# A change to a kernel

A Trainium2 kernel in Tile for eight cores. Each change is traced through the code before it is run; then its result is given, and at the end why.

## The inputs

From the reference program:

~~~python
kernel_name = 'mk_seq_preln_d1_jaxref_r8_ee266e'
~~~

The reference program's inputs, by name, type and shape, before any split over the cores:

~~~text
L0_attn_x: bfloat16 [16, 256, 256]
L0_attn_w_q_down: bfloat16 [192, 256]
L0_attn_q_norm_w: bfloat16 [192]
L0_attn_w_q_nope: bfloat16 [2048, 192]
L0_attn_w_q_rope: bfloat16 [1024, 192]
L0_attn_w_kv_down: bfloat16 [64, 256]
L0_attn_kv_norm_w: bfloat16 [64]
L0_attn_w_k_nope: bfloat16 [2048, 64]
L0_attn_w_v_up: bfloat16 [2048, 64]
L0_attn_w_k_rope: bfloat16 [64, 256]
L0_attn_w_o: bfloat16 [256, 2048]
L0_ffn_up_kernel: bfloat16 [256, 1024]
L0_ffn_up_bias: bfloat16 [1024]
L0_ffn_down_kernel: bfloat16 [1024, 256]
L0_ffn_down_bias: bfloat16 [256]
~~~

## The kernel

This version passes the check below.

~~~python
from contextlib import ExitStack
import numpy as np
import ml_dtypes
import concourse.bass as bass
import concourse.tile as tile
from concourse import mybir
from concourse.kernels.custom_comms.mesh import tile_mesh_allgather_device
ALL = ("core_a", "core_b", "hbm")
GROUPS = [list(range(8))]
F32 = mybir.dt.float32
BF = mybir.dt.bfloat16
I32 = mybir.dt.int32
U16 = mybir.dt.uint16
AF = mybir.ActivationFunctionType
OP = mybir.AluOpType
AX = mybir.AxisListType
SHIFT = 55.0
SCALE = 192.0 ** -0.5
def input_shard_spec():
    return {
        "L0_attn_x": (ALL, None, None),
        "L0_attn_w_v_up": (ALL, None),
        "L0_attn_w_o": (None, ALL),
        "L0_ffn_up_kernel": (None, ALL),
        "L0_ffn_down_kernel": (ALL, None),
    }
def _tables():
    inv = 1.0 / 10000.0 ** (np.arange(0, 64, 2, dtype=np.float32) / 64.0)
    fr = np.arange(256, dtype=np.float32)[:, None] * inv[None, :]
    cos, sin = np.cos(fr), np.sin(fr)
    q = np.stack([np.tile(cos.T, (4, 1)), np.tile(sin.T, (4, 1))], axis=1)
    k = np.stack([cos.reshape(2, 128, 32), sin.reshape(2, 128, 32)], axis=0)
    k = k.transpose(2, 1, 0, 3)
    k = np.ascontiguousarray(k).astype(np.float32).reshape(128, 128)
    first = np.concatenate([np.eye(128).astype(ml_dtypes.bfloat16).view(np.float32), k], axis=1)
    return np.ascontiguousarray(first), q.astype(ml_dtypes.bfloat16)
def kernel(tc, ins, outs):
    nc = tc.nc
    out = outs[0]
    x = ins["L0_attn_x"]
    cst_np, qtab_np = _tables()
    cst_d = nc.inline_tensor(cst_np, name="cst")
    qtab_d = nc.inline_tensor(qtab_np, name="qtab")
    with (
        tc.sbuf_pool(name="const", bufs=1) as cp,
        tc.sbuf_pool(name="work", bufs=2) as wk,
        ExitStack() as stack,
    ):
        early = ExitStack()
        banks = [early.enter_context(tc.psum_pool(name=f"bank{i}", bufs=1)) for i in range(8)]
        def C(shape, dt, name):
            return cp.tile(shape, dt, name=name)
        def bank(i, shape, dt, name):
            return banks[i].tile(shape, dt, name=name, tag="p")
        def psm(shape, dt, name):
            return pools["m"].tile(shape, dt, name=name, tag="m")
        def pso(shape, dt, name):
            return pools["o"].tile(shape, dt, name=name, tag="o")
        pools = {}
        cst = C([128, 192], F32, "cst")
        ident = cst[:, 0:64].bitcast(BF)
        ktab = cst[:, 64:192].rearrange("p (t c d) -> p t c d", t=2, c=2)
        x_sb = C([128, 4, 256], BF, "x_sb")
        natq = C([96, 2, 256], BF, "natq")
        natk = C([128, 256], BF, "natk")
        wqp = C([128, 3104], BF, "wq")
        wq = wqp[:, 0:3072].rearrange("p (h e q) -> p h e q", h=8, e=2)
        wk_ = C([128, 8, 2, 64], BF, "wk_")
        wr = C([128, 8, 192], BF, "wr")
        qtab = C([128, 2, 256], BF, "qtab_sb")
        nw = C([128, 256], BF, "nw")
        upb = C([8, 128], BF, "upb")
        upw = C([128, 2, 128], BF, "upw")
        dnw = C([128, 256], BF, "dnw")
        wv = C([128, 2, 64], BF, "wv")
        wo = C([128, 2, 256], BF, "wo")
        dbias = C([128, 256], BF, "dbias")
        def row(name, n):
            return ins[name][:].rearrange("(a b) -> a b", a=1).broadcast_to([128, n])
        xr = x[:, :, :].rearrange("b (s p) h -> p (b s) h", p=128)
        nc.sync.dma_start(out=x_sb[:, 0:2, :], in_=xr[:, 0:2, :])
        nc.scalar.dma_start(out=cst[:], in_=cst_d[:, :])
        nc.sync.dma_start(out=natq[:], in_=ins["L0_attn_w_q_down"][:, :].rearrange("(a p) h -> p a h", p=96))
        nc.sync.dma_start(out=natk[0:64, :], in_=ins["L0_attn_w_kv_down"][:, :])
        nc.sync.dma_start(out=natk[64:128, :], in_=ins["L0_attn_w_k_rope"][:, :])
        nc.sync.dma_start(out=wr[:], in_=ins["L0_attn_w_q_rope"][:, :].rearrange("(r j) q -> r j q", j=8))
        nc.sync.dma_start(out=x_sb[:, 2:4, :], in_=xr[:, 2:4, :])
        nc.sync.dma_start(out=wq, in_=ins["L0_attn_w_q_nope"][:, :].rearrange("(h p e) q -> p h e q", p=128, e=2))
        nc.sync.dma_start(out=wk_[:], in_=ins["L0_attn_w_k_nope"][:, :].rearrange("(h p e) q -> p h e q", p=128, e=2))
        nc.gpsimd.dma_start(out=nw[:, 0:192], in_=row("L0_attn_q_norm_w", 192))
        nc.gpsimd.dma_start(out=nw[:, 192:256], in_=row("L0_attn_kv_norm_w", 64))
        nc.gpsimd.dma_start(out=dnw[:], in_=ins["L0_ffn_down_kernel"][:, :])
        nc.gpsimd.dma_start(out=upw[:], in_=ins["L0_ffn_up_kernel"][:, :].rearrange("(k p) f -> p k f", p=128))
        nc.sync.dma_start(out=qtab[:], in_=qtab_d[:, :, :])
        nc.sync.dma_start(out=wo[:], in_=ins["L0_attn_w_o"][:, :].rearrange("(k p) v -> p k v", p=128))
        nc.sync.dma_start(out=wv[:], in_=ins["L0_attn_w_v_up"][:, :].rearrange("(h v) l -> v h l", v=128))
        nc.sync.dma_start(out=upb[:], in_=ins["L0_ffn_up_bias"][:].rearrange("(a b) -> a b", a=8))
        nc.sync.dma_start(out=dbias[:], in_=row("L0_ffn_down_bias", 256))
        nshift = C([128, 1], F32, "nshift")
        eps5 = C([128, 1], F32, "eps5")
        eps6 = C([128, 1], F32, "eps6")
        nhalf = C([128, 4], F32, "nhalf")
        kt_tok = C([128, 4, 129], BF, "kt_tok")
        st = C([128, 4, 6], F32, "st")
        mv = C([128, 4, 2], F32, "mv")
        rs1 = C([128, 4], F32, "rs1")
        xn = C([128, 4, 256], BF, "xn")
        xnT = C([128, 2, 512], BF, "xnT")
        cqT = C([96, 2, 512], BF, "cqT")
        Kp = C([128, 512], BF, "Kp")
        ss = C([128, 4, 2], F32, "ss")
        rr = C([128, 4, 2], F32, "rr")
        wT = C([128, 2, 320], BF, "wT")
        junk = C([128, 256], BF, "junk")
        R = C([96, 2, 2, 16, 4, 8], BF, "R")
        M = C([96, 2, 1024], BF, "M")
        vcol = C([128, 8], F32, "vcol")
        pack = C([128, 768], BF, "pack")
        pall = C([128, 8, 768], BF, "pall")
        Qps, abs_, t1s, t3s = [], [], [], []
        for b in range(2):
            Qps.append(C([128, 4, 4, 256], BF, f"Qp{b}"))
            abs_.append(C([128, 2, 4, 256], BF, f"ab{b}"))
            t1s.append(C([128, 4, 256], BF, f"t1{b}"))
            t3s.append(C([128, 4, 256], BF, f"t3{b}"))
        def rsqrt_cols(dst, src, n, eps):
            nc.gpsimd.tensor_scalar(dst, src, eps, None, op0=OP.add)
            nc.gpsimd.tensor_tensor(dst, dst, nhalf[:, 0:n], op=OP.pow)
        def rsqrt_act(dst, src, n, eps):
            lt = wk.tile([128, n], F32, name="lt")
            nc.scalar.activation(lt[:], src, AF.Ln, bias=(eps5 if eps == 1e-5 else eps6)[:], scale=1.0)
            nc.scalar.activation(dst, lt[:], AF.Exp, scale=-0.5)
        def ln1_stats(b, parts=(0, 1)):
            for i in parts:
                t = 2 * b + i
                nc.vector.bn_stats(st[:, t, :], x_sb[:, t, :])
                nc.vector.bn_aggr(mv[:, t, :], st[:, t, :])
        def ln1_apply(b):
            rsqrt_act(rs1[:, 2 * b:2 * b + 2], mv[:, 2 * b:2 * b + 2, 1], 2, 1e-5)
            for t in (2 * b, 2 * b + 1):
                nc.vector.tensor_scalar(xn[:, t, :], x_sb[:, t, :], mv[:, t, 0:1], rs1[:, t:t + 1], op0=OP.subtract, op1=OP.mult)
        def down_weights():
            for kk in range(2):
                p = bank(1 + kk, [128, 320], BF, "wTp")
                cs = slice(kk * 128, kk * 128 + 128)
                for a in range(2):
                    nc.tensor.transpose(p[:, a * 96:a * 96 + 96], natq[:, a, cs], ident[0:96, 0:96])
                nc.tensor.transpose(p[:, 192:320], natk[:, cs], ident)
                nc.scalar.copy(wT[:, kk, :], p[:])
        def x_transposed(b):
            p = bank(4, [128, 2, 256], BF, "xnTp")
            for i in range(2):
                for kk in range(2):
                    nc.tensor.transpose(p[:, kk, i * 128:i * 128 + 128], xn[:, 2 * b + i, kk * 128:kk * 128 + 128], ident)
            nc.vector.tensor_copy(xnT[:, :, b * 256:b * 256 + 256], p[:])
        def proj_mm(b, bk):
            prs = [bank(bk[i], [128, 256], F32, "pr")[:] for i in range(2)]
            pk = bank(bk[2], [128, 2, 64], F32, "prk")
            for i in range(2):
                t = 2 * b + i
                for kk in range(2):
                    nc.tensor.matmul(prs[i], lhsT=xnT[:, kk, t * 128:t * 128 + 128], rhs=wT[:, kk, 0:256], start=(kk == 0), stop=(kk == 1))
            for i in range(2):
                t = 2 * b + i
                for kk in range(2):
                    nc.tensor.matmul(pk[:, i, :], lhsT=xnT[:, kk, t * 128:t * 128 + 128], rhs=wT[:, kk, 256:320], start=(kk == 0), stop=(kk == 1))
            return prs, pk
        def proj_norm(b, prs):
            for i in range(2):
                t = 2 * b + i
                nc.scalar.activation(junk[:, 0:192], prs[i][:, 0:192], AF.Square, scale=192.0 ** -0.5, accum_out=ss[:, t, 0:1])
                nc.scalar.activation(junk[:, 192:256], prs[i][:, 192:256], AF.Square, scale=0.125, accum_out=ss[:, t, 1:2])
            s2 = ss[:, 2 * b:2 * b + 2, :].rearrange("p t c -> p (t c)")
            r2 = rr[:, 2 * b:2 * b + 2, :].rearrange("p t c -> p (t c)")
            rsqrt_act(r2, s2, 4, 1e-6)
        def rope_k(b, pk):
            m1 = wk.tile([128, 2, 2, 32], F32, name="m1")
            m2 = wk.tile([128, 2, 2, 32], F32, name="m2")
            for i in range(2):
                prk = pk[:, i, :].rearrange("p (a d) -> p a d", a=2)
                cosb = ktab[:, i, 0:1, :].broadcast_to([128, 2, 32])
                sinb = ktab[:, i, 1:2, :].broadcast_to([128, 2, 32])
                nc.vector.tensor_tensor(m1[:, i], prk, cosb, op=OP.mult)
                nc.vector.tensor_tensor(m2[:, i], prk, sinb, op=OP.mult)
            kk_ = kt_tok[:, 2 * b:2 * b + 2, :]
            nc.gpsimd.tensor_tensor(kk_[:, :, 0:32], m1[:, :, 0, :], m2[:, :, 1, :], op=OP.subtract)
            nc.gpsimd.tensor_tensor(kk_[:, :, 32:64], m1[:, :, 1, :], m2[:, :, 0, :], op=OP.add)
        cqs = [C([128, 192], BF, f"cq{t}") for t in range(4)]
        def latents_q(b, prs):
            for i in range(2):
                nc.vector.scalar_tensor_tensor(cqs[2 * b + i][:], prs[i][:, 0:192], rr[:, 2 * b + i, 0:1], nw[:, 0:192], op0=OP.mult, op1=OP.mult)
        def latents_qT(b, p2):
            for i in range(2):
                for c in range(2):
                    nc.tensor.transpose(p2[:, c, i * 128:i * 128 + 128], cqs[2 * b + i][:, c * 96:c * 96 + 96], ident)
            nc.vector.tensor_copy(cqT[:, :, b * 256:b * 256 + 256], p2[:])
        def latents_kv(b, prs):
            for i in range(2):
                t = 2 * b + i
                nc.vector.scalar_tensor_tensor(kt_tok[:, t, 64:128], prs[i][:, 192:256], rr[:, t, 1:2], nw[:, 192:256], op0=OP.mult, op1=OP.mult)
        def keys(b, p3):
            for i in range(2):
                nc.tensor.transpose(p3[:, i * 128:i * 128 + 128], kt_tok[:, 2 * b + i, 0:128], ident)
            nc.scalar.copy(Kp[:, b * 256:b * 256 + 256], p3[:])
        def rope_weights_mm(c, bk):
            pb = bank(bk, [96, 8, 128], BF, "pb")
            for j in range(8):
                nc.tensor.transpose(pb[:, j, :], wr[:, j, c * 96:c * 96 + 96], ident)
            return pb
        def rope_weights_out(c, a, pb, copy):
            sv = pb[:].rearrange("p j (h a d) -> p a h d j", h=16, a=2)
            copy(R[:, c, a], sv[:, a])
        def absorbed_weights(c, bk):
            pa = [bank(i, [128, 512], F32, "pa") for i in bk]
            for J in range(8):
                for e in range(2):
                    for h2 in range(2):
                        ps = slice(64 * h2, 64 * h2 + 64)
                        o = J * 384 + e * 192 + c * 96
                        nc.tensor.matmul(pa[h2][:, J * 64:J * 64 + 64], lhsT=wqp[ps, o:o + 128], rhs=wk_[ps, J, e, :], start=(e == 0), stop=(e == 1))
            Mv = M[:, c, :].rearrange("p (j h l) -> p j h l", j=8, h=2)
            for h2 in range(2):
                nc.scalar.copy(Mv[:, :, h2, :], pa[h2][0:96, :].rearrange("p (j l) -> p j l", j=8))
        def rope_mm(b, g, dst):
            bs = slice(b * 256, b * 256 + 256)
            for a in range(2):
                for c in range(2):
                    l = R[:, c, a, 4 * g:4 * g + 4].rearrange("p h d j -> p (h d j)")
                    nc.tensor.matmul(dst[:, a, :], lhsT=l, rhs=cqT[:, c, bs], start=(c == 0), stop=(c == 1))
            return dst
        def rope_out(b, g, dst):
            nc.scalar.copy(abs_[b][:, :, g, :], dst)
        def rope_rot(b, g2, eng=None):
            gs = slice(2 * g2, 2 * g2 + 2)
            A, B = abs_[b][:, 0, gs, :], abs_[b][:, 1, gs, :]
            t1, t3 = t1s[b], t3s[b]
            cosb = qtab[:, 0:1, :].broadcast_to([128, 2, 256])
            sinb = qtab[:, 1:2, :].broadcast_to([128, 2, 256])
            t2 = wk.tile([128, 2, 256], BF, name="t2")
            t4 = wk.tile([128, 2, 256], BF, name="t4")
            Q = Qps[b]
            first = b == 0 and g2 == 0
            eng = eng or nc.vector
            def place(a, e, ta, tb, op):
                for h4 in range(4):
                    ps = slice(32 * h4, 32 * h4 + 32)
                    dst = Q[32 * a:32 * a + 32, h4, gs, :]
                    if first:
                        (nc.gpsimd if h4 == 3 else nc.vector).tensor_tensor(dst, ta[ps, gs], tb[ps], op=op)
                    else:
                        if h4 == 0:
                            e.tensor_tensor(ta[:, gs], ta[:, gs], tb[:], op=op)
                        (nc.gpsimd if h4 % 2 else nc.sync).dma_start(out=dst, in_=ta[ps, gs])
            nc.vector.tensor_tensor(t1[:, gs], A, cosb, op=OP.mult)
            nc.vector.tensor_tensor(t2[:], B, sinb, op=OP.mult)
            if first:
                place(0, nc.vector, t1, t2, OP.subtract)
            eng.tensor_tensor(t3[:, gs], B, cosb, op=OP.mult)
            eng.tensor_tensor(t4[:], A, sinb, op=OP.mult)
            if not first:
                place(0, nc.vector, t1, t2, OP.subtract)
            place(1, eng, t3, t4, OP.add)
        def latent_mm(b, jj, dst):
            bs = slice(b * 256, b * 256 + 256)
            for j in range(2):
                J = jj * 2 + j
                for c in range(2):
                    nc.tensor.matmul(dst[:, j, :], lhsT=M[:, c, J * 128:J * 128 + 128], rhs=cqT[:, c, bs], start=(c == 0), stop=(c == 1))
            return dst
        def latent_out(b, jj, dst, copy):
            Q2 = Qps[b][:, :, jj, :].rearrange("p (j e) q -> p e j q", e=2)
            for e in range(2):
                copy(Q2[64:128, e], dst[64 * e:64 * e + 64])
        wt_ = C([128, 16, 32], BF, "wt_")
        wa = C([128, 16, 32], BF, "wa")
        qa = C([128, 16, 32], BF, "qa")
        hi = C([128, 512], BF, "hi")
        lo = C([128, 512], BF, "lo")
        lo2 = C([128, 512], BF, "lo2")
        g4 = C([128, 16, 32], BF, "g4")
        g5 = C([128, 4, 128], BF, "g5")
        sclb = C([128, 16], BF, "sclb")
        iscb = C([128, 16], BF, "iscb")
        g5f = g5[:].rearrange("p a b -> p (a b)").bitcast(U16)
        wtf = wt_[:].rearrange("p a b -> p (a b)").bitcast(U16)
        def quant_a():
            pq = bank(1, [128, 4, 128], BF, "pq")
            for kk in range(2):
                nc.tensor.transpose(pq[:, 2 + kk, :], dnw[:, kk * 128:kk * 128 + 128], ident)
            for kk in range(2):
                nc.tensor.transpose(pq[:, kk, :], upw[:, kk, :], ident)
            nc.vector.tensor_copy(wt_[:].rearrange("p a b -> p (a b)"), pq[:].rearrange("p a b -> p (a b)"))
        def quant_b():
            nc.vector.tensor_scalar(wa[:].rearrange("p a b -> p (a b)").bitcast(U16), wtf, 0x7FFF, None, op0=OP.bitwise_and)
            amax = C([128, 16], F32, "amax")
            nc.vector.tensor_reduce(amax[:], wa[:], axis=AX.X, op=OP.max)
            nc.vector.tensor_scalar(amax[:], amax[:], 1e-30, None, op0=OP.max)
            p2e = C([128, 16], F32, "p2e")
            nc.vector.tensor_scalar(p2e[:].bitcast(I32), amax[:].bitcast(I32), 0x7F800000, None, op0=OP.bitwise_and)
            nc.vector.tensor_scalar(sclb[:], p2e[:], 0.25, None, op0=OP.mult)
            isc = C([128, 16], F32, "isc")
            nc.vector.reciprocal(isc[:], sclb[:])
            nc.vector.tensor_copy(iscb[:], isc[:])
            nc.gpsimd.tensor_tensor(qa[:], wa[:], iscb[:].unsqueeze(2).broadcast_to([128, 16, 32]), op=OP.mult)
        def quant_c():
            qf = qa[:].rearrange("p a b -> p (a b)")
            nc.vector.tensor_scalar(lo[:], qf, 0.25, 0.5, op0=OP.is_ge, op1=OP.mult)
            nc.vector.tensor_scalar(lo2[:], qf, 0.75, 0.5, op0=OP.is_ge, op1=OP.mult)
            nc.vector.tensor_scalar(hi[:], qf, 1.0, None, op0=OP.max)
            nc.vector.tensor_scalar(hi[:].bitcast(U16), hi[:].bitcast(U16), 0x20, None, op0=OP.add)
            nc.vector.tensor_scalar(hi[:].bitcast(U16), hi[:].bitcast(U16), 0xFFC0, None, op0=OP.bitwise_and)
            nc.vector.tensor_scalar(hi[:], hi[:], 6.0, -1.0, op0=OP.min, op1=OP.add)
            nc.vector.tensor_scalar(g5f, wtf, 0x8000, None, op0=OP.bitwise_and)
            nc.gpsimd.tensor_tensor(lo[:], lo[:], lo2[:], op=OP.add)
            nc.gpsimd.tensor_tensor(hi[:], hi[:], lo[:], op=OP.add)
            nc.gpsimd.tensor_tensor(g4[:], hi[:].rearrange("p (a b) -> p a b", a=16), sclb[:].unsqueeze(2).broadcast_to([128, 16, 32]), op=OP.mult)
        def quant_d(pz):
            nc.vector.tensor_tensor(g5f, g5f, g4[:].rearrange("p a b -> p (a b)").bitcast(U16), op=OP.bitwise_or)
            for kk in range(4):
                nc.tensor.transpose(pz[:, kk, :], g5[:, kk, :], ident)
            nc.vector.tensor_copy(pack[:, 0:512], pz[:].rearrange("p a b -> p (a b)"))
        woT = C([128, 2, 256], BF, "woT")
        def value_weights_a(pw):
            for h in range(2):
                for kk in range(2):
                    nc.tensor.transpose(pw[:, h, kk * 128:kk * 128 + 128], wo[:, kk, h * 128:h * 128 + 128], ident)
            nc.vector.tensor_copy(woT[:], pw[:])
        def value_weights_b(pn):
            nc.tensor.matmul(pn[0:64, :], lhsT=wv[:, 0, :], rhs=woT[:, 0, :], start=True, stop=True)
            nc.tensor.matmul(pn[64:128, :], lhsT=wv[:, 1, :], rhs=woT[:, 1, :], start=True, stop=True)
            nc.scalar.copy(pack[:, 512:768], pn[:])
        def up_bias(vps):
            nc.tensor.transpose(vps[:], upb[:], ident[0:8, 0:8])
            nc.vector.tensor_copy(vcol[:], vps[:])
        warm = C([128, 512], BF, "warm")
        def keep_warm(n):
            pwm = bank(7, [128, 512], F32, "pwm")
            for _ in range(n):
                nc.tensor.matmul(pwm[:], lhsT=warm[:, 0:128], rhs=warm[:], start=True, stop=True)
        ET = mybir.EngineType
        stack.enter_context(tc.manual_schedule(engines={ET.PE, ET.Activation, ET.DVE, ET.Pool}))
        nc.scalar.preload_act_table_set("natural_log_exp_and_others")
        nc.vector.memset(warm[:], 0.0)
        nc.vector.memset(eps5[:], 1e-5)
        nc.vector.memset(eps6[:], 1e-6)
        nc.vector.memset(nshift[:], -SHIFT)
        nc.vector.memset(wqp[:, 3072:3104], 0.0)
        nc.gpsimd.memset(nhalf[:], -0.5)
        nc.gpsimd.memset(kt_tok[:, :, 128:129], 1.0)
        V = nc.vector.tensor_copy
        A = nc.scalar.copy
        HB = [128, 2, 256]
        keep_warm(5)
        ln1_stats(0)
        ln1_apply(0)
        down_weights()
        keep_warm(1)
        x_transposed(0)
        ln1_stats(1, (0,))
        pb0 = rope_weights_mm(0, 5)
        prs0, pk0 = proj_mm(0, (6, 3, 0))
        for a in range(2):
            rope_weights_out(0, a, pb0, V)
        ln1_stats(1, (1,))
        quant_a()
        pb1 = rope_weights_mm(1, 2)
        proj_norm(0, prs0)
        for a in range(2):
            rope_weights_out(1, a, pb1, A)
        keep_warm(2)
        latents_q(0, prs0)
        latents_qT(0, bank(4, [96, 2, 256], BF, "p2"))
        latents_kv(0, prs0)
        rope_k(0, pk0)
        ln1_apply(1)
        r0 = rope_mm(0, 0, bank(5, HB, F32, "pr2")[:])
        r1 = rope_mm(0, 1, bank(7, HB, F32, "pr2")[:])
        rope_out(0, 0, r0)
        rope_out(0, 1, r1)
        absorbed_weights(0, (1, 2))
        x_transposed(1)
        rope_rot(0, 0)
        absorbed_weights(1, (6, 3))
        keys(0, bank(0, [128, 256], BF, "p3"))
        r2 = rope_mm(0, 2, bank(5, HB, F32, "pr2")[:])
        r3 = rope_mm(0, 3, bank(7, HB, F32, "pr2")[:])
        rope_out(0, 2, r2)
        rope_out(0, 3, r3)
        l0 = latent_mm(0, 0, bank(1, HB, F32, "pl")[:])
        l1 = latent_mm(0, 1, bank(2, HB, F32, "pl")[:])
        latent_out(0, 0, l0, A)
        latent_out(0, 1, l1, A)
        prs1, pk1 = proj_mm(1, (4, 5, 3))
        proj_norm(1, prs1)
        rope_rot(0, 1)
        latents_q(1, prs1)
        latents_kv(1, prs1)
        rope_k(1, pk1)
        early.close()
        ps_s = stack.enter_context(tc.psum_pool(name="ps_s", bufs=2, reuse_waits="tile"))
        pools["o"] = stack.enter_context(tc.psum_pool(name="ps_o", bufs=1, reuse_waits="tile"))
        pools["m"] = stack.enter_context(tc.psum_pool(name="ps_m", bufs=2, reuse_waits="tile"))
        rl = C([128, 2, 4, 2, 4], F32, "rl")
        x2 = C([128, 4, 256], F32, "x2")
        xn2 = C([128, 4, 256], BF, "xn2")
        xn2T = C([128, 2, 512], BF, "xn2T")
        y = C([128, 4, 256], BF, "y")
        OT0 = C([128, 8, 256], BF, "OT0")
        OT1 = C([128, 8, 256], BF, "OT1")
        OTs = (OT0, OT1)
        Ps = {}
        Ons = {}
        def S(k, kt):
            b, g2, hp = k // 4, k % 4 // 2, k % 2
            if kt == 0:
                Ps[k] = wk.tile([128, 2, 2, 2, 256], BF, name="P", bufs=3)
            sc = ps_s.tile([128, 2, 512], F32, name="sc", tag="s")
            for i in range(2):
                nc.tensor.matmul(
                    sc[:, i, :], lhsT=Kp[:, b * 256 + kt * 128:b * 256 + kt * 128 + 128],
                    rhs=Qps[b][:, 2 * hp + i, 2 * g2:2 * g2 + 2, :].rearrange("p g q -> p (g q)"),
                    start=True, stop=True,
                )
            nc.scalar.activation(Ps[k][:, kt].rearrange("p h g q -> p (h g q)"), sc[:].rearrange("p h q -> p (h q)"), AF.Exp, bias=nshift[:], scale=SCALE)
        def AV(k):
            b, P = k // 4, Ps[k]
            Ons[k] = wk.tile([128, 2, 4, 64], BF, name="On", bufs=3)
            o = pso([128, 2, 512], F32, "o")
            ov = o[:, :, 0:260].rearrange("p t (h l) -> p t h l", h=4)
            for qt in range(2):
                for gi in range(2):
                    for hi_ in range(2):
                        for kt in range(2):
                            nc.tensor.matmul(
                                ov[:, qt, 2 * gi + hi_, :], lhsT=P[:, kt, hi_, gi, qt * 128:qt * 128 + 128],
                                rhs=kt_tok[:, 2 * b + kt, 64:129], start=(kt == 0), stop=(kt == 1),
                            )
            r = rl[:, b, k % 4, :, :]
            nc.vector.reciprocal(r, ov[:, :, :, 64])
            nc.vector.tensor_tensor(Ons[k][:], ov[:, :, :, 0:64], r.unsqueeze(3).broadcast_to([128, 2, 4, 64]), op=OP.mult)
        def T(k):
            b, g2, hp = k // 4, k % 4 // 2, k % 2
            pt = psm([128, 2, 2, 128], BF, "pt")
            for gi in range(2):
                for qt in range(2):
                    nc.tensor.transpose(pt[:, gi, qt, :], Ons[k][:, qt, 2 * gi:2 * gi + 2, :].rearrange("p h l -> p (h l)"), ident)
            OTv = OTs[b][:].rearrange("p (g h) q -> p g h q", h=2)
            nc.vector.tensor_copy(OTv[:, 2 * g2:2 * g2 + 2, hp, :], pt[:].rearrange("p j a q -> p j (a q)"))
        st2 = C([128, 4, 6], F32, "st2")
        mv2 = C([128, 4, 2], F32, "mv2")
        rs2 = C([128, 4], F32, "rs2")
        def oproj_mm(po, b, qt, J, first, last):
            nc.tensor.matmul(po, lhsT=OTs[b][:, J, qt * 128:qt * 128 + 128], rhs=pall[:, J, 512:768], start=first, stop=last)
        def oproj_group(po, k):
            g2, hp = k % 4 // 2, k % 2
            for qt in range(2):
                for gi in range(2):
                    oproj_mm(po[:, qt, :], 1, qt, 4 * g2 + 2 * gi + hp, k == 4 and gi == 0 and qt == 0, k == 7 and gi == 1 and qt == 1)
        def ln2_a(b, po, rsqrt):
            T = slice(2 * b, 2 * b + 2)
            nc.vector.tensor_tensor(x2[:, T, :], po[:], x_sb[:, T, :], op=OP.add)
            for t in (2 * b, 2 * b + 1):
                nc.vector.bn_stats(st2[:, t, :], x2[:, t, :])
            for t in (2 * b, 2 * b + 1):
                nc.vector.bn_aggr(mv2[:, t, :], st2[:, t, :])
            rsqrt(rs2[:, T], mv2[:, T, 1], 2, 1e-5)
            for t in (2 * b, 2 * b + 1):
                nc.vector.tensor_scalar(xn2[:, t, :], x2[:, t, :], mv2[:, t, 0:1], rs2[:, t:t + 1], op0=OP.subtract, op1=OP.mult)
            for t in (2 * b, 2 * b + 1):
                nc.gpsimd.tensor_tensor(x2[:, t, :], x2[:, t, :], dbias[:], op=OP.add)
        def ln2_b(b):
            p = psm([128, 2, 256], BF, "xnTp2")
            for qt in range(2):
                t = 2 * b + qt
                for kk in range(2):
                    nc.tensor.transpose(p[:, kk, qt * 128:qt * 128 + 128], xn2[:, t, kk * 128:kk * 128 + 128], ident)
            nc.vector.tensor_copy(xn2T[:, :, b * 256:b * 256 + 256], p[:])
        hTs = [C([128, 8, 256], BF, f"hT{b}") for b in range(2)]
        def up(b, f2, alloc):
            bs = slice(b * 256, b * 256 + 256)
            pu = alloc(HB, F32, "pu")
            for i in range(2):
                f = 2 * f2 + i
                for kk in range(2):
                    nc.tensor.matmul(pu[:, i, :], lhsT=pall[:, f, kk * 128:kk * 128 + 128], rhs=xn2T[:, kk, bs], start=(kk == 0), stop=(kk == 1))
            return pu
        def gelu(b, f2, pu):
            for i in range(2):
                f = 2 * f2 + i
                nc.scalar.activation(hTs[b][:, f, :], pu[:, i, :], AF.Gelu_apprx_tanh, bias=vcol[:, f:f + 1], scale=1.0)
        def down(b, pd, f2):
            for f in (2 * f2, 2 * f2 + 1):
                for qt in range(2):
                    nc.tensor.matmul(pd[:, qt, 0:256], lhsT=hTs[b][:, f, qt * 128:qt * 128 + 128], rhs=pall[:, f, 256:512], start=(f == 0), stop=(f == 7))
        def finish(b, pd):
            for qt in range(2):
                t = 2 * b + qt
                nc.vector.tensor_tensor(y[:, t, :], pd[:, qt, 0:256], x2[:, t, :], op=OP.add)
        S(0, 0)
        l2 = latent_mm(0, 2, psm(HB, F32, "pl")[:])
        S(0, 1)
        latent_out(0, 2, l2, A)
        l3 = latent_mm(0, 3, psm(HB, F32, "pl")[:])
        S(1, 0)
        latent_out(0, 3, l3, A)
        latents_qT(1, psm([96, 2, 256], BF, "p2"))
        r0 = rope_mm(1, 0, psm(HB, F32, "pr2")[:])
        S(1, 1)
        rope_out(1, 0, r0)
        AV(0)
        quant_b()
        r1 = rope_mm(1, 1, psm(HB, F32, "pr2")[:])
        S(2, 0)
        rope_out(1, 1, r1)
        T(0)
        r2 = rope_mm(1, 2, psm(HB, F32, "pr2")[:])
        S(2, 1)
        rope_out(1, 2, r2)
        AV(1)
        rope_rot(1, 0)
        r3 = rope_mm(1, 3, psm(HB, F32, "pr2")[:])
        S(3, 0)
        rope_out(1, 3, r3)
        T(1)
        quant_c()
        l0 = latent_mm(1, 0, psm(HB, F32, "pl")[:])
        S(3, 1)
        latent_out(1, 0, l0, A)
        AV(2)
        l1 = latent_mm(1, 1, psm(HB, F32, "pl")[:])
        latent_out(1, 1, l1, V)
        keys(1, psm([128, 256], BF, "p3"))
        T(2)
        rope_rot(1, 1)
        quant_d(psm([128, 4, 128], BF, "pz"))
        S(4, 0)
        AV(3)
        value_weights_a(psm([128, 2, 256], BF, "pw"))
        S(4, 1)
        T(3)
        value_weights_b(psm([128, 256], F32, "pn"))
        tile_mesh_allgather_device(tc, pall[:], pack[:], "R p f -> S p R f", replica_groups=GROUPS)
        l2 = latent_mm(1, 2, psm(HB, F32, "pl")[:])
        S(5, 0)
        latent_out(1, 2, l2, A)
        l3 = latent_mm(1, 3, psm(HB, F32, "pl")[:])
        S(5, 1)
        latent_out(1, 3, l3, V)
        AV(4)
        up_bias(psm([128, 8], BF, "vps"))
        S(6, 0)
        T(4)
        S(6, 1)
        AV(5)
        po0 = psm(HB, F32, "po")
        for qt in range(2):
            for J in range(8):
                oproj_mm(po0[:, qt, :], 0, qt, J, J == 0, J == 7)
        ln2_a(0, po0, rsqrt_act)
        S(7, 0)
        T(5)
        ln2_b(0)
        po1 = psm(HB, F32, "po")
        oproj_group(po1, 4)
        S(7, 1)
        AV(6)
        oproj_group(po1, 5)
        T(6)
        oproj_group(po1, 6)
        def s2(shape, dt, name):
            return ps_s.tile([128, 2, 512], dt, name=name, tag="s")[:, 0, :].rearrange("p (i q) -> p i q", i=2)
        us = [up(0, 0, s2)]
        AV(7)
        gelu(0, 0, us[0])
        us.append(up(0, 1, s2))
        gelu(0, 1, us[1])
        T(7)
        oproj_group(po1, 7)
        us.append(up(0, 2, s2))
        ln2_a(1, po1, rsqrt_cols)
        gelu(0, 2, us[2])
        us.append(up(0, 3, s2))
        gelu(0, 3, us[3])
        pd0 = pso([128, 2, 512], F32, "pd")
        for f2 in range(4):
            down(0, pd0, f2)
        ln2_b(1)
        finish(0, pd0)
        us = [up(1, 0, s2), up(1, 1, s2), up(1, 2, psm), up(1, 3, psm)]
        for f2 in range(4):
            gelu(1, f2, us[f2])
        pd1 = pso([128, 2, 512], F32, "pd")
        for f2 in range(4):
            down(1, pd1, f2)
        finish(1, pd1)
        yall = C([128, 8, 1024], BF, "yall")
        tile_mesh_allgather_device(tc, yall[:], y[:].rearrange("p t h -> p (t h)"), "R p f -> S p R f", replica_groups=GROUPS)
        for r in range(8):
            eng = nc.sync if r % 2 else nc.scalar
            eng.dma_start(
                out=out[2 * r:2 * r + 2, :, :].rearrange("b (s p) h -> p (b s) h", p=128),
                in_=yall[:, r, :].rearrange("p (t h) -> p t h", t=4),
            )
~~~

## The check

Each version is built for the chip and then run in the instruction-level simulator with its race detector on. The run must end, and the outputs must be finite and agree with the reference within bounds. A version can fail by a data race, a semaphore race, a deadlock, NaN or inf, wrong values, a read of memory that it has not written, or a refusal by the build. The simulator fills memory that was never written with NaN and refuses most reads of bytes that still belong to an earlier tile. Tile gives a tile its slot at its first write; tiles of one tag take their slots in the order in which the code first writes them, while other ready work may be reordered; a deadlock over slots is found when the kernel is built.

## Change 1, to the kernel above

~~~diff
--- before.py
+++ after.py
@@ -47,16 +47,21 @@
         ExitStack() as stack,
     ):
         early = ExitStack()
-        banks = [early.enter_context(tc.psum_pool(name=f"bank{i}", bufs=1)) for i in range(8)]
+        banks = {}
+        for name in ("o", "m0", "m1"):
+            banks[name] = stack.enter_context(tc.psum_pool(name=f"ps_{name}", bufs=1))
+        for name in ("s0", "s1", "s2", "s3"):
+            banks[name] = early.enter_context(tc.psum_pool(name=f"ps_{name}", bufs=1))
         def C(shape, dt, name):
             return cp.tile(shape, dt, name=name)
         def bank(i, shape, dt, name):
             return banks[i].tile(shape, dt, name=name, tag="p")
+        turn = [0]
         def psm(shape, dt, name):
-            return pools["m"].tile(shape, dt, name=name, tag="m")
+            turn[0] ^= 1
+            return bank(("m1", "m0")[turn[0]], shape, dt, name)
         def pso(shape, dt, name):
-            return pools["o"].tile(shape, dt, name=name, tag="o")
-        pools = {}
+            return bank("o", shape, dt, name)
         cst = C([128, 192], F32, "cst")
         ident = cst[:, 0:64].bitcast(BF)
         ktab = cst[:, 64:192].rearrange("p (t c d) -> p t c d", t=2, c=2)
@@ -141,21 +146,22 @@
                 nc.vector.tensor_scalar(xn[:, t, :], x_sb[:, t, :], mv[:, t, 0:1], rs1[:, t:t + 1], op0=OP.subtract, op1=OP.mult)
         def down_weights():
             for kk in range(2):
-                p = bank(1 + kk, [128, 320], BF, "wTp")
+                p = bank(("s0", "s1")[kk], [128, 320], BF, "wTp")
                 cs = slice(kk * 128, kk * 128 + 128)
                 for a in range(2):
                     nc.tensor.transpose(p[:, a * 96:a * 96 + 96], natq[:, a, cs], ident[0:96, 0:96])
                 nc.tensor.transpose(p[:, 192:320], natk[:, cs], ident)
                 nc.scalar.copy(wT[:, kk, :], p[:])
         def x_transposed(b):
-            p = bank(4, [128, 2, 256], BF, "xnTp")
+            p = bank("m0", [128, 2, 256], BF, "xnTp")
             for i in range(2):
                 for kk in range(2):
                     nc.tensor.transpose(p[:, kk, i * 128:i * 128 + 128], xn[:, 2 * b + i, kk * 128:kk * 128 + 128], ident)
             nc.vector.tensor_copy(xnT[:, :, b * 256:b * 256 + 256], p[:])
         def proj_mm(b, bk):
-            prs = [bank(bk[i], [128, 256], F32, "pr")[:] for i in range(2)]
-            pk = bank(bk[2], [128, 2, 64], F32, "prk")
+            pr = pso([128, 2, 512], F32, "pr")
+            prs = [pr[:, i, 0:256] for i in range(2)]
+            pk = bank(bk, [128, 2, 64], F32, "prk")
             for i in range(2):
                 t = 2 * b + i
                 for kk in range(2):
@@ -211,7 +217,7 @@
             sv = pb[:].rearrange("p j (h a d) -> p a h d j", h=16, a=2)
             copy(R[:, c, a], sv[:, a])
         def absorbed_weights(c, bk):
-            pa = [bank(i, [128, 512], F32, "pa") for i in bk]
+            pa = bk()
             for J in range(8):
                 for e in range(2):
                     for h2 in range(2):
@@ -239,7 +245,7 @@
             t2 = wk.tile([128, 2, 256], BF, name="t2")
             t4 = wk.tile([128, 2, 256], BF, name="t4")
             Q = Qps[b]
-            first = b == 0 and g2 == 0
+            first = False
             eng = eng or nc.vector
             def place(a, e, ta, tb, op):
                 for h4 in range(4):
@@ -271,6 +277,10 @@
             Q2 = Qps[b][:, :, jj, :].rearrange("p (j e) q -> p e j q", e=2)
             for e in range(2):
                 copy(Q2[64:128, e], dst[64 * e:64 * e + 64])
+        def latent_pair_out(b, p, dst, copy):
+            Q2 = Qps[b][:, :, 2 * p:2 * p + 2, :].rearrange("p (j e) g q -> p e g j q", e=2)
+            for e in range(2):
+                copy(Q2[64:128, e], dst[64 * e:64 * e + 64])
         wt_ = C([128, 16, 32], BF, "wt_")
         wa = C([128, 16, 32], BF, "wa")
         qa = C([128, 16, 32], BF, "qa")
@@ -284,7 +294,7 @@
         g5f = g5[:].rearrange("p a b -> p (a b)").bitcast(U16)
         wtf = wt_[:].rearrange("p a b -> p (a b)").bitcast(U16)
         def quant_a():
-            pq = bank(1, [128, 4, 128], BF, "pq")
+            pq = bank("s0", [128, 4, 128], BF, "pq")
             for kk in range(2):
                 nc.tensor.transpose(pq[:, 2 + kk, :], dnw[:, kk * 128:kk * 128 + 128], ident)
             for kk in range(2):
@@ -334,7 +344,7 @@
             nc.vector.tensor_copy(vcol[:], vps[:])
         warm = C([128, 512], BF, "warm")
         def keep_warm(n):
-            pwm = bank(7, [128, 512], F32, "pwm")
+            pwm = bank("m1", [128, 512], F32, "pwm")
             for _ in range(n):
                 nc.tensor.matmul(pwm[:], lhsT=warm[:, 0:128], rhs=warm[:], start=True, stop=True)
         ET = mybir.EngineType
@@ -357,49 +367,50 @@
         keep_warm(1)
         x_transposed(0)
         ln1_stats(1, (0,))
-        pb0 = rope_weights_mm(0, 5)
-        prs0, pk0 = proj_mm(0, (6, 3, 0))
+        pb0 = rope_weights_mm(0, "s2")
+        prs0, pk0 = proj_mm(0, "s3")
         for a in range(2):
             rope_weights_out(0, a, pb0, V)
         ln1_stats(1, (1,))
         quant_a()
-        pb1 = rope_weights_mm(1, 2)
+        pb1 = rope_weights_mm(1, "s1")
         proj_norm(0, prs0)
         for a in range(2):
             rope_weights_out(1, a, pb1, A)
         keep_warm(2)
         latents_q(0, prs0)
-        latents_qT(0, bank(4, [96, 2, 256], BF, "p2"))
+        latents_qT(0, bank("m0", [96, 2, 256], BF, "p2"))
         latents_kv(0, prs0)
         rope_k(0, pk0)
         ln1_apply(1)
-        r0 = rope_mm(0, 0, bank(5, HB, F32, "pr2")[:])
-        r1 = rope_mm(0, 1, bank(7, HB, F32, "pr2")[:])
+        r0 = rope_mm(0, 0, bank("s2", HB, F32, "pr2")[:])
+        r1 = rope_mm(0, 1, bank("m1", HB, F32, "pr2")[:])
         rope_out(0, 0, r0)
         rope_out(0, 1, r1)
-        absorbed_weights(0, (1, 2))
+        def m_pair():
+            t = pso([128, 2, 512], F32, "pa")
+            return [t[:, 0], t[:, 1]]
+        absorbed_weights(0, m_pair)
         x_transposed(1)
         rope_rot(0, 0)
-        absorbed_weights(1, (6, 3))
-        keys(0, bank(0, [128, 256], BF, "p3"))
-        r2 = rope_mm(0, 2, bank(5, HB, F32, "pr2")[:])
-        r3 = rope_mm(0, 3, bank(7, HB, F32, "pr2")[:])
+        absorbed_weights(1, lambda: [bank(n, [128, 512], F32, "pa")[:] for n in ("s0", "s3")])
+        keys(0, bank("s1", [128, 256], BF, "p3"))
+        r2 = rope_mm(0, 2, bank("s2", HB, F32, "pr2")[:])
+        r3 = rope_mm(0, 3, bank("m1", HB, F32, "pr2")[:])
         rope_out(0, 2, r2)
         rope_out(0, 3, r3)
-        l0 = latent_mm(0, 0, bank(1, HB, F32, "pl")[:])
-        l1 = latent_mm(0, 1, bank(2, HB, F32, "pl")[:])
+        prs1, pk1 = proj_mm(1, "m0")
+        proj_norm(1, prs1)
+        rope_rot(0, 1)
+        l0 = latent_mm(0, 0, bank("s0", HB, F32, "pl")[:])
+        l1 = latent_mm(0, 1, bank("s3", HB, F32, "pl")[:])
         latent_out(0, 0, l0, A)
         latent_out(0, 1, l1, A)
-        prs1, pk1 = proj_mm(1, (4, 5, 3))
-        proj_norm(1, prs1)
-        rope_rot(0, 1)
         latents_q(1, prs1)
         latents_kv(1, prs1)
         rope_k(1, pk1)
         early.close()
         ps_s = stack.enter_context(tc.psum_pool(name="ps_s", bufs=2, reuse_waits="tile"))
-        pools["o"] = stack.enter_context(tc.psum_pool(name="ps_o", bufs=1, reuse_waits="tile"))
-        pools["m"] = stack.enter_context(tc.psum_pool(name="ps_m", bufs=2, reuse_waits="tile"))
         rl = C([128, 2, 4, 2, 4], F32, "rl")
         x2 = C([128, 4, 256], F32, "x2")
         xn2 = C([128, 4, 256], BF, "xn2")
@@ -413,7 +424,7 @@
         def S(k, kt):
             b, g2, hp = k // 4, k % 4 // 2, k % 2
             if kt == 0:
-                Ps[k] = wk.tile([128, 2, 2, 2, 256], BF, name="P", bufs=3)
+                Ps[k] = wk.tile([128, 2, 2, 2, 256], BF, name="P", bufs=4)
             sc = ps_s.tile([128, 2, 512], F32, name="sc", tag="s")
             for i in range(2):
                 nc.tensor.matmul(
@@ -497,57 +508,57 @@
                 t = 2 * b + qt
                 nc.vector.tensor_tensor(y[:, t, :], pd[:, qt, 0:256], x2[:, t, :], op=OP.add)
         S(0, 0)
-        l2 = latent_mm(0, 2, psm(HB, F32, "pl")[:])
+        l2 = latent_mm(0, 2, bank("m1", HB, F32, "pl")[:])
+        latents_qT(1, pso([96, 2, 256], BF, "p2"))
+        quant_b()
+        latent_out(0, 2, l2, A)
         S(0, 1)
-        latent_out(0, 2, l2, A)
-        l3 = latent_mm(0, 3, psm(HB, F32, "pl")[:])
+        l3 = latent_mm(0, 3, bank("m0", HB, F32, "pl")[:])
+        r01 = pso([128, 2, 2, 256], F32, "pr2")
+        for i in range(2):
+            rope_mm(1, i, r01[:, i])
+        nc.scalar.copy(abs_[1][:, :, 0:2, :].rearrange("p a g q -> p g a q"), r01[:])
+        latent_out(0, 3, l3, A)
         S(1, 0)
-        latent_out(0, 3, l3, A)
-        latents_qT(1, psm([96, 2, 256], BF, "p2"))
-        r0 = rope_mm(1, 0, psm(HB, F32, "pr2")[:])
+        rope_rot(1, 0)
+        r2 = rope_mm(1, 2, bank("m1", HB, F32, "pr2")[:])
+        r3 = rope_mm(1, 3, bank("m0", HB, F32, "pr2")[:])
+        rope_out(1, 2, r2)
+        rope_out(1, 3, r3)
         S(1, 1)
-        rope_out(1, 0, r0)
+        quant_c()
+        rope_rot(1, 1, nc.gpsimd)
+        l01 = pso([128, 2, 2, 256], F32, "pl")
+        for i in range(2):
+            latent_mm(1, i, l01[:, i])
+        latent_pair_out(1, 0, l01, A)
+        keys(1, bank("m1", [128, 256], BF, "p3"))
+        S(2, 0)
+        quant_d(bank("m0", [128, 4, 128], BF, "pz"))
+        value_weights_a(bank("m1", [128, 2, 256], BF, "pw"))
+        S(2, 1)
         AV(0)
-        quant_b()
-        r1 = rope_mm(1, 1, psm(HB, F32, "pr2")[:])
-        S(2, 0)
-        rope_out(1, 1, r1)
+        value_weights_b(bank("m0", [128, 256], F32, "pn"))
+        tile_mesh_allgather_device(tc, pall[:], pack[:], "R p f -> S p R f", replica_groups=GROUPS)
+        l2 = latent_mm(1, 2, bank("m1", HB, F32, "pl")[:])
+        S(3, 0)
+        latent_out(1, 2, l2, A)
         T(0)
-        r2 = rope_mm(1, 2, psm(HB, F32, "pr2")[:])
-        S(2, 1)
-        rope_out(1, 2, r2)
         AV(1)
-        rope_rot(1, 0)
-        r3 = rope_mm(1, 3, psm(HB, F32, "pr2")[:])
-        S(3, 0)
-        rope_out(1, 3, r3)
+        S(3, 1)
+        l3 = latent_mm(1, 3, psm(HB, F32, "pl")[:])
+        latent_out(1, 3, l3, A)
+        AV(2)
         T(1)
-        quant_c()
-        l0 = latent_mm(1, 0, psm(HB, F32, "pl")[:])
-        S(3, 1)
-        latent_out(1, 0, l0, A)
-        AV(2)
-        l1 = latent_mm(1, 1, psm(HB, F32, "pl")[:])
-        latent_out(1, 1, l1, V)
-        keys(1, psm([128, 256], BF, "p3"))
+        S(4, 0)
         T(2)
-        rope_rot(1, 1)
-        quant_d(psm([128, 4, 128], BF, "pz"))
-        S(4, 0)
+        S(4, 1)
         AV(3)
-        value_weights_a(psm([128, 2, 256], BF, "pw"))
-        S(4, 1)
+        up_bias(psm([128, 8], BF, "vps"))
+        S(5, 0)
         T(3)
-        value_weights_b(psm([128, 256], F32, "pn"))
-        tile_mesh_allgather_device(tc, pall[:], pack[:], "R p f -> S p R f", replica_groups=GROUPS)
-        l2 = latent_mm(1, 2, psm(HB, F32, "pl")[:])
-        S(5, 0)
-        latent_out(1, 2, l2, A)
-        l3 = latent_mm(1, 3, psm(HB, F32, "pl")[:])
         S(5, 1)
-        latent_out(1, 3, l3, V)
         AV(4)
-        up_bias(psm([128, 8], BF, "vps"))
         S(6, 0)
         T(4)
         S(6, 1)
~~~

### Trace

1. The diff, in order.
 - Pools: eight `bank{i}` pools are replaced by `banks` entries `o`, `m0`, `m1` (on `stack`) and `s0`..`s3` (on `early`), all `bufs=1`, tag `p`.
 - `psm` flips `turn[0]` and picks `m0` or `m1`. `pso` goes to `o`. `pools` is gone.
 - `down_weights` uses `s0`/`s1`; `x_transposed` uses `m0`; `proj_mm` puts `pr` in both halves of `o` and `prk` in a named bank.
 - `absorbed_weights` takes a callable. `rope_rot` has `first = False`. `latent_pair_out` is new. `quant_a` uses `s0`; `keep_warm` uses `m1`.
 - The early sequence is renamed, and `proj_mm(1)` moves ahead of `l0`/`l1`.
 - `P` goes from 3 to 4 buffers.
 - The main sequence from `S(0, 0)` to `S(6, 0)` is reordered; the tail after it is unchanged.

2. PSUM space. `o` holds at most [128,2,512] F32, 4096 bytes or 2 banks. `m0` and `m1` take 1 each and `s0`..`s3` take 4, making 8. The Trainium skill gives 8 banks of 2 KiB per partition. `early.close()` frees 4, and `ps_s` takes 2 × 2 banks. The sum closes at 8 in both phases. `P` adds 2·2·2·256·2 = 4096 bytes of SBUF; the large tiles (`pall` 12288, `yall` 16384, two `Qp` of 8192) leave the total well below 208 KiB.

3. New operands. `pr[:, i, 0:256]` starts at a bank boundary, so each matmul stays within one bank. `r01[:, i]` is [128,2,256] F32, one bank. The copy from `r01` (p g a q) meets `abs_[1][:, :, 0:2, :].rearrange("p a g q -> p g a q")`, with shapes [128,2,2,256] on both sides. In `latent_pair_out`, `Q2[64:128, e]` is [64, g=2, j=2, 256], and `l01[64e:64e+64]` is [64, i=2, j=2, 256], with i the pair index jj. The old index h4 = 2j+e is kept. In `m_pair`, `t[:, 0]` is [128,512], and `pa[h2][0:96, :]` has the same shape as before. ScalarE reads PSUM and writes SBUF here, which is legal.

4. Does `first = False` leave a Q row unwritten? In `place`, h4 = 0 performs the full-tile operation into `ta`, and all four h4 values then issue a DMA from `ta[ps, gs]` to `Q[32a:32a+32, h4, gs, :]`. With a = 0 and 1, partitions 0..63 are written for each g pair, and the latent copies fill 64..127. All rows are covered before `S(0, 0)`: `latent_out(0, 0)` and `latent_out(0, 1)` precede it, and g 0 and 1 come from `rope_rot(0, 0)`. For `S(2, 0)`, g2 = 1 needs jj 2 and 3, written by `latent_out(0, 2)` and `(0, 3)` earlier.

5. Early slots, each a single buffer: does any new tile's first write precede the old tile's last read?
 - `s0`: wTp, pq, pa, l0; each is copied out before the next.
 - `s1`: wTp, pb1, p3; pb1 is drained by `rope_weights_out(1, a, pb1, A)`.
 - `s2`: pb0, r0, r2, in order.
 - `s3`: prk, whose last read is `rope_k(0, pk0)`, then pa, then l1.
 - `o`: pr (last read `latents_kv(0, prs0)`), the m_pair tile, pr again (last read `latents_kv(1, prs1)`).
 - `m0`: xnTp, p2, xnTp, prk (read by `rope_k(1, pk1)`).
 - `m1`: warm tiles, r1, r3.
 No overlap is found.

6. Explicit banks in the main sequence. `m1`: l2 drained by `latent_out(0, 2)`, r2 by `rope_out(1, 2)`, p3, pw, then l2 drained by `latent_out(1, 2)`. `m0`: l3, r3, pz, pn; each is drained before the next. `o`: p2, r01, l01, then the AV tiles; each is drained in turn. For batch 1, `rope_rot` and the latent copies of g 0..1 precede `S(4, 0)`. `latent_out(1, 3)` precedes `S(6, 0)`.

7. Work buffers. Four `P` slots carry P0..P3; `S(4, 0)` needs P0, and `AV(0)` read it earlier. `On` has three slots: On0..On2 are live at most together, and `T(0)` precedes `AV(3)`. The `pack` writers, `quant_d` and `value_weights_b`, both precede the all-gather. `quant_c` follows `quant_b`. These places close.

8. Now `psm`, by hand. `turn` starts at 0 and the flip comes first, so call 1 gives `("m1","m0")[1]`, which is `m0`. Odd calls take `m0` and even calls take `m1`. Calls in order: 1 T(0) m0; 2 l3 m1; 3 T(1) m0; 4 T(2) m1; 5 vps m0; 6 T(3) m1; 7 T(4) m0; 8 po0 m1; 9 T(5) m0; 10 `ln2_b(0)` m1; 11 po1 m0; 12 T(6) m1; 13 T(7) m0. Up to call 12, is each predecessor drained? po0 is read by `ln2_a(0, po0, rsqrt_act)` before call 10, T(5) is copied before call 11, and xnTp2 is copied before call 12. Those close.

9. Call 13 against call 11: is po1 finished when T(7) first writes `m0`? po1 is written by `oproj_group(po1, 4)`, `5`, `6`, and after T(7) by `oproj_group(po1, 7)`. Its reader is `ln2_a(1, po1, rsqrt_cols)`, later still. So po1 is live across T(7), and both tiles name pool `m0`, tag `p`, `bufs=1`.

10. Could the orders avoid a cycle? T(7)'s transposes write `pt`, which needs the slot of po1. The slot comes free only after `nc.vector.tensor_tensor(x2[:, T, :], po[:], ...)`. That read needs `oproj_group(po1, 7)`, whose `lhsT=OTs[b][:, J, ...]` for J = 4·1+2gi+1 = 5 and 7 is written by T(7)'s own `tensor_copy`. The loop is a data loop: T(7) waits for po1's release, and po1's last matmuls wait for T(7). `manual_schedule` covers PE and DVE, so code order holds too. No reordering breaks it.

11. Why did the old form escape? Its pool `m` had two buffers under one tag, so po1 kept one slot while T(6) and T(7) used the other in turn. Strict alternation by call parity removes that choice: T(6) takes `m1`, and T(7) must take the held `m0`.

12. Weighing: steps 2 to 7 leave no earlier fault. The slot cycle between po1 and T(7) in `m0` is certain on every schedule and visible when slots are assigned. The forecast is a deadlock over slots, found when the kernel is built.

Verdict before the run: it deadlocks (chance of passing: 3 in 100).

### Result

The version deadlocked.

~~~text
concourse.bass_interp.DeadlockException: Deadlock detected!
Tile pt_1003 (needed by I-1004, InstMatmult from kernel.py::457) is waiting for a slot of tag 'p' of pool 'ps_m0' (bufs=1); all of that tag's slots are held by po_926.
If the tiles on a line above must be live at the same time, raise bufs= for their tag or give some of them another tag.
Core 0, ins I-1005, InstMatmult from kernel.py::457 deadlocked waiting for instruction I-1004, InstMatmult from kernel.py::457 to start in instruction I-1005
Core 0, ins I-1006, InstMatmult from kernel.py::457 deadlocked waiting for instruction I-1004, InstMatmult from kernel.py::457 to start in instruction I-1006
Core 0, ins I-1008, InstTensorCopy from kernel.py::459 deadlocked waiting for instruction I-1004, InstMatmult from kernel.py::457 to complete in instruction I-1008
Core 0, ins I-1008, InstTensorCopy from kernel.py::459 deadlocked waiting for instruction I-1006, InstMatmult from kernel.py::457 to complete in instruction I-1008
Core 0, ins I-1008, InstTensorCopy from kernel.py::459 deadlocked waiting for instruction I-1007, InstMatmult 
~~~

## Trying a fix

Steps 9 and 10 found it: pt_1003 is the pt tile of T(7), po_926 is po1, and both fall to ps_m0 with bufs=1. The repair gives T(7) m1, free after T(6); an extra flip of turn just before T(7) supplies that.

~~~diff
--- before.py
+++ after.py
@@ -586,4 +586,5 @@
         us.append(up(0, 1, s2))
         gelu(0, 1, us[1])
+        turn[0] ^= 1
         T(7)
         oproj_group(po1, 7)
~~~

T(6) leaves turn at 0; the extra flip makes it 1, so T(7) takes m1, whose T(6) tile is copied out. ln2_b(1) then takes m0 after ln2_a(1) has read po1, up(1, 2) takes m1 and up(1, 3) takes m0 after the xn2T copy. No space is added. The remaining risk is a fault in the reordered middle that the deadlock hid; a recount of its slots and orders shows none. Chance of passing: 88 in 100.

The patched version passed the check.

The run confirms that the extra flip removes the slot cycle and that the reordered middle hid no second fault that the check finds; the patched version was not run on a chip. The patch cures the fault for the check. It keeps every line of the change. `T(7)` must wait in m1 for the copy of `T(6)`, so those two tiles cannot overlap, as with pool `m` while po1 held its other slot.

## Why change 1 failed

A tile takes its slot at its first write, and with `bufs=1` and one tag the next tile waits until the last use of the one before. That rule comes from the statement of the check and from the pool lines. Before the change, pool `m` with `bufs=2` protected these lines: po1 held one buffer, and any later tile could take whichever one was free.

On a chip. The build stops while the instructions are being ordered, so no program exists and nothing reaches a chip.

The trace in hindsight. The forecast was right and reached by the real cause. Step 8's parity count decided it, and steps 9 and 10 closed the cycle; all three hold on a recount.

The 8 banks of step 2, its 4096 bytes for `P` and the J = 5 and 7 of step 10 recount correctly. The patched version shows that the early bank renaming, the `o` tiles and the reordered middle pass the check.

To carry over. When a two-buffer pool is split into two one-buffer pools chosen by alternation, number the calls and look for a tile that stays live across two later calls, since the second of them returns to its slot.
